# Macaron block: routed expert feed-forward layers around causal attention, with normalisation

A Trainium2 kernel in raw Bass, and a series of changes to it. Each change is traced through the code, then its result is given.

The kernel runs phases that each open a block with one instruction queue per engine, ordered by counting semaphores. `token_stats` walks 16 blocks of four 128-token tiles: sync loads into four `x_row` slots, the vector engine takes mean and variance, Pool computes the roots with `pow`, the vector engine writes the normalised `xn`, and the tensor engine transposes and projects it. Its `vare`, `bn`, `xn`, `xn_t` and PSUM buffers have two slots, so a writer must wait for the reader of two blocks earlier. `attention` pipelines 32 batches in turns of 12 steps, with four `qs`, `kb` and `vp` slots; batch parts travel through the DRAM buffers `qkd`, and the sync and scalar queues load `kb` and `qs` from there. Each engine waits on counts computed from the batch index, and `dma_count` converts a batch number into a DMA semaphore value.

## The inputs

The reference program's inputs, by name, type and shape:

~~~text
L0_attn_batch: float32 [32, 256, 128]
L0_attn_W_qkv: float32 [128, 384]
L0_attn_u_qkv: float32 [384]
L0_attn_sigma_qkv: float32 [1]
L0_attn_W_proj: float32 [128, 128]
L0_attn_u_proj: float32 [128]
L0_attn_sigma_proj: float32 [1]
L0_ffn_waff: float32 [8, 128]
L0_ffn_W1: float32 [8, 128, 512]
L0_ffn_b1: float32 [8, 512]
L0_ffn_W2: float32 [8, 512, 128]
L0_ffn_b2: float32 [8, 128]
L0_ffn_affinity_threshold: float32 []
~~~

## The kernel

This version passes the check below. Parts that the changes do not touch are left out, as marked.

~~~python
import numpy as np
import concourse.bass as bass
from concourse import mybir
from contextlib import ExitStack
F32 = mybir.dt.float32
BF16 = mybir.dt.bfloat16
I32 = mybir.dt.int32
ALU = mybir.AluOpType
ACT = mybir.ActivationFunctionType
AX = mybir.AxisListType
P = 128
D = 128
E, F = 8, 512
FC = F // P
B, S = 32, 256
TPB = S // P
T = B * S
NT = T // P
G = E + 1
NS = NT + G - 1
U = 8
BANK = 512
NSX = NS + U
XW = D + 4
H, HD = 16, 8
HP = H // 2
NQ = 4
ROWS = 96
MAGIC = 1.5 * 2 ** 23
LN_EPS = 1e-5
TIE = -1e-37
def ds(start, n):
    return bass.ds(start, n)
class Mem:
    def __init__(self, nc, ctx):
        self.nc, self.ctx, self.sems = nc, ctx, []
        ctx.callback(self.clear)
# ... lines 38 to 46 left out
    def sb(self, name, shape, dt=F32):
        return self.ctx.enter_context(self.nc.sbuf_tensor(name, shape, dt))
    def ps(self, name, shape, dt=F32):
        size = int(np.prod(shape[1:]))
        whole = self.ctx.enter_context(self.nc.psum_tensor(name, [P, -(-size // BANK) * BANK], dt))
        out = whole[:, 0:size]
        return out if len(shape) == 2 else out.rearrange("p (a b) -> p a b", a=shape[1])
    def sem(self, name):
        sem = self.ctx.enter_context(self.nc.semaphore(name))
        self.sems.append(sem.num)
        return sem
class Steps:
    def __init__(self, engine, sem):
        self.engine, self.sem, self.n = engine, sem, 0
    def step(self, ins):
        self.n += 1
        ins.then_inc(self.sem, 1)
        self.engine.wait_ge(self.sem, self.n)
def preamble(nc, m, io, c):
    ctx = ExitStack()
    with ctx:
# ... lines 68 to 100 left out
        N_SMALL = 10
        parts = (slice(0, 3 * D), slice(3 * D, 4 * D))
        @blk.sync
        def _(sp):
            for dst, src in [
                (waff_n[:, :], io["waff"]),
                (b1_chunks[:, :], io["b1"].rearrange("e (c p) -> (e c) p", p=P)),
                (b2_rows[:, :], io["b2"]),
                (w_raw[:, parts[0]], io["wqkv"]),
                (w_raw[:, parts[1]], io["wproj"]),
                (u_row[:, parts[0]], io["uqkv"].partition_broadcast(P)),
                (u_row[:, parts[1]], io["uproj"].partition_broadcast(P)),
                (sig[:, 0:1], io["sqkv"].partition_broadcast(P)),
                (sig[:, 1:2], io["sproj"].partition_broadcast(P)),
                (c.thr[:, :], io["thr"].partition_broadcast(P)),
            ]:
                sp.dma_start(dst, src).then_inc(w_in, 16)
            sp.dma_start(c.w2[:, 0:E, :, :], io["w2"].rearrange("e (c p) d -> p e c d", p=P)).then_inc(w_ffn, 16)
            sp.dma_start(c.w1[:, 0:E, :], io["w1"].rearrange("e d f -> d e f")).then_inc(w_ffn, 16)
            sp.wait_ge(filled, 3)
            sp.wait_ge(const_split, 3)
            for r in range(3):
                sp.dma_start(c.cst[r:r + 1, :, :], const_parts[:, r, :].unsqueeze(1)).then_inc(parts_out, 16)
            sp.wait_ge(parts_out, 16 * 3)
            sp.wait_ge(w_ffn, 32)
        @blk.gpsimd
        def _(pool):
# ... lines 128 to 155 left out
            g.affine_select(out=c.mask[:, :, :], in_=c.mask[:, :, :], compare_op=ALU.is_ge, fill=-3e38,
                            base=0, pattern=[[0, 4], [-1, P]], channel_multiplier=1).then_inc(made, 1)
            for k in range(NQ):
                g.memset(c.vp[k][:, :, :, HD + 1:32], 0.0).then_inc(blank, 1)
                g.memset(c.vp[k][:, :, :, HD:HD + 1], 1.0).then_inc(blank, 1)
# ... lines 161 to 167 left out
        def _(act):
            act.wait_ge(selected, 1)
            for k in range(NQ):
                nc.scalar.activation(c.kb[k][ROWS:P, :, :, :], sel[ROWS:P, :].unsqueeze(1).unsqueeze(3).to_broadcast([P - ROWS, HP, 2, S]),
                                     ACT.Copy).then_inc(minus, 1)
            act.wait_ge(b1_t, 1)
            act.wait_ge(filled, 3)
            nc.scalar.activation(gelu_b1[:, :].rearrange("p (e w) -> p e w", e=E)[:, :, 0:E * FC:E],
                                 pm[0][:, 0:E * FC].rearrange("p (e f) -> p e f", e=E), ACT.Gelu).then_inc(b1_g, 1)
            nc.scalar.activation(c.b1t[:, 0:E, :], pm[0][:, 0:E * FC].rearrange("p (e f) -> p e f", e=E), ACT.Copy).then_inc(b1_kept, 1)
        @blk.tensor
        def _(pe):
            pe.wait_ge(w_in, 16 * N_SMALL)
            pe.wait_ge(early, 5)
            nc.tensor.transpose(pm[0][:, 0:E * FC], b1_chunks[:, :], c.ident[0:E * FC, 0:E * FC]).then_inc(b1_t, 1)
            nc.tensor.transpose(pm[1][:, 0:E], waff_n[:, :], c.ident[0:E, 0:E]).then_inc(small_t, 1)
            pe.wait_ge(ask, 1)
            nc.tensor.matmul(pm[1][:, 16:16 + E], c.ones[:, :], sq[:, :], start=True, stop=True).then_inc(told, 1)
            pe.wait_ge(ask, 2)
            nc.tensor.matmul(pm[4][:, 0:2], c.ones[:, :], col[:, 2:4], start=True, stop=True).then_inc(told, 1)
            pe.wait_ge(ask, 3)
            for w in range(2):
                last = nc.tensor.matmul(pm[5][:, parts[w]], v_bc[w][:, :], w_raw[:, parts[w]], start=True, stop=True)
            last.then_inc(told, 1)
            pe.wait_ge(ask, 4)
            nc.tensor.matmul(pm[4][:, 0:2], c.ones[:, :], col[:, 2:4], start=True, stop=True).then_inc(told, 1)
            pe.wait_ge(b1_g, 1)
            pe.wait_ge(w_ffn, 32)
            for n in range(E * FC):
                last = nc.tensor.matmul(pm[2][0:E, 0:D], gelu_b1[:, n * E:(n + 1) * E], c.w2[:, n // FC, n % FC, :],
                                        start=(n == 0), stop=(n == E * FC - 1))
            last.then_inc(k_done, 1)
            pe.wait_ge(ask, 5)
            nc.tensor.matmul(pm[3][0:G, 0:D], c.ones[0:E, 0:G], b2_rows[:, :], start=True, stop=True).then_inc(told, 1)
        @blk.vector
        def _(dve):
# ... lines 204 to 206 left out
            v.tensor_reduce(sel[:, :], pick[:, :, :], axis=AX.X, op=ALU.add).then_inc(selected, 1)
            for k in range(NQ):
                v.memset(c.kb[k][0:ROWS, :, :, :].bitcast(F32), 0.0).then_inc(minus, 1)
                v.memset(c.qs[k][ROWS:P, :, :].bitcast(F32), 0.0).then_inc(minus, 1)
# ... lines 211 to 260 left out
            dve.wait_ge(told, 5)
            s.step(v.tensor_tensor(const_rows[:, :], pm[3][0:G, 0:D], own_rows[:, :], ALU.subtract))
            for r in range(3):
                rows = const_rows if r == 0 else rest_rows
                s.step(v.tensor_copy(const_parts[:, r, :], rows[:, :]))
                v.tensor_tensor(rest_rows[:, :], rows[:, :], const_parts[:, r, :], ALU.subtract).then_inc(const_split, 1)
                dve.wait_ge(const_split, r + 1)
def token_stats(nc, m, io, c, x_dram):
    ctx = ExitStack()
    with ctx:
        t = Mem(nc, ctx)
        TS = 4
        NB = NT // TS
        NX = 4
        x_row = [t.sb(f"ts_x{k}", [P, TS, XW]) for k in range(NX)]
        bn = t.sb("ts_bn", [P, 2, TS, 6])
        vare = t.sb("ts_vare", [P, 2, TS, 2])
        powers = t.sb("ts_powers", [P, TS, 2])
        xn = [t.sb(f"ts_xn{k}", [P, TS, D]) for k in range(2)]
        xn_t = [t.sb(f"ts_xnt{k}", [P, TS * P]) for k in range(2)]
        p_t = [t.ps(f"ts_pt{k}", [P, TS * P]) for k in range(2)]
        p_n = [t.ps(f"ts_pn{k}", [P, TS, E]) for k in range(2)]
        x_in = [t.sem(f"ts_in{k}") for k in range(NX)]
        x_out = [t.sem(f"ts_out{k}") for k in range(NX)]
        pad, bn_done, mv_done, var_done, rstd, xnorm_done, xn_done, tr, tr_out, num, num_out = (
            t.sem(f"ts_{n}") for n in "pad bn mv var rstd xnorm xn tr tro num numo".split())
        passed = t.sem("ts_passed")
        blk = ctx.enter_context(nc.Block())
        x_v = x_dram.rearrange("(b k p) d -> p b k d", k=TS, p=P)
        row_v = io["rows"].rearrange("(b k p) w -> p b k w", k=TS, p=P)
        def wait(eng, s, n):
            if not isinstance(n, int) or n > 0:
                eng.wait_ge(s, n)
        def run(eng, step):
            for k in range(NX):
                step(k, k, k == 0, False)
            with eng.Fori(1, NB // NX - 1) as i:
                for k in range(NX):
                    step(i * NX + k, k, False, False)
            for k in range(NX):
                step(NB - NX + k, k, False, k == NX - 1)
        @blk.sync
        def _(sp):
            def load(b, k, first, last):
                if not isinstance(b, int) or b >= NX:
                    sp.wait_ge(x_out[k], (b - k) * (16 // NX))
                    sp.sem_inc(passed, 1)
                    sp.wait_ge(xn_done, (b - (NX - 1)) * TS)
                    sp.sem_inc(passed, 1)
                    sp.wait_ge(xnorm_done, b - (NX - 1))
                    sp.sem_inc(passed, 1)
                sp.dma_start(x_row[k][:, :, 0:D], x_v[:, ds(b, 1), :, :]).then_inc(x_in[k], 16)
            run(sp, load)
        @blk.gpsimd
        def _(pool):
            g = nc.gpsimd
            g.memset(powers[:, :, 0:1], -0.5).then_inc(pad, 1)
            g.memset(powers[:, :, 1:2], 0.5).then_inc(pad, 1)
            for k in range(NX):
                g.memset(x_row[k][:, :, D + 3:XW], 0.0).then_inc(pad, 1)
            pool.wait_ge(pad, NX + 2)
            def roots(b, k, first, last):
                pool.wait_ge(var_done, b + 1)
                g.tensor_tensor(x_row[k][:, :, D + 1:D + 3], vare[:, k % 2, :, :], powers[:, :, :], ALU.pow).then_inc(rstd, 1)
                pool.wait_ge(rstd, b + 1)
                g.tensor_tensor(c.xnorm[:, ds(b * TS, TS)], x_row[k][:, :, D + 1], x_row[k][:, :, D + 2], ALU.mult).then_inc(xnorm_done, 1)
            run(pool, roots)
        @blk.scalar
        def _(act):
            act.wait_ge(pad, NX + 2)
            def numbers(b, k):
                act.wait_ge(num, b + 1)
                nc.scalar.activation(c.num[:, ds(b * TS, TS), :], p_n[k % 2][:, :, :], ACT.Copy).then_inc(num_out, 1)
            def step(b, k, first, last):
                act.wait_ge(rstd, b + 1)
                act.dma_start(row_v[:, ds(b, 1), :, :], x_row[k][:, :, :]).then_inc(x_out[k], 16)
                act.wait_ge(tr, b * TS + TS)
                nc.scalar.activation(xn_t[k % 2][:, :], p_t[k % 2][:, :], ACT.Copy).then_inc(tr_out, 1)
                if not first:
                    numbers(b - 1, (k - 1) % NX)
                if last:
                    numbers(b, k)
            run(act, step)
            for k in range(NX):
                act.wait_ge(x_out[k], 16 * (NB // NX))
        @blk.vector
        def _(dve):
            v = nc.vector
            def stats(b, k):
                q = k % 2
                dve.wait_ge(x_in[k], b * (16 // NX) + (16 - k * (16 // NX)))
                for j in range(TS):
                    v.bn_stats(bn[:, q, j, :], x_row[k][:, j, 0:D]).then_inc(bn_done, 1)
                dve.wait_ge(bn_done, b * TS + TS)
                dve.sem_inc(passed, 1)
                for j in range(TS):
                    v.bn_aggr(x_row[k][:, j, D:D + 2], bn[:, q, j, :]).then_inc(mv_done, 1)
                dve.wait_ge(mv_done, b * TS + TS)
                v.tensor_copy(vare[:, q, :, 1], x_row[k][:, :, D + 1])
                v.tensor_scalar(vare[:, q, :, 0], x_row[k][:, :, D + 1], LN_EPS, None, ALU.add).then_inc(var_done, 1)
            def norm(b, k):
                dve.wait_ge(rstd, b + 1)
                wait(dve, tr, (b - 1) * TS)
                for j in range(TS):
                    v.tensor_scalar(xn[k % 2][:, j, :], x_row[k][:, j, 0:D], x_row[k][:, j, D:D + 1],
                                    x_row[k][:, j, D + 1:D + 2], ALU.subtract, ALU.mult).then_inc(xn_done, 1)
            def step(b, k, first, last):
                if first:
                    stats(b, k)
                if not last:
                    stats(b + 1, (k + 1) % NX)
                norm(b, k)
            run(dve, step)
        @blk.tensor
        def _(pe):
            def project(b, k):
                q = k % 2
                pe.wait_ge(tr_out, b + 1)
                wait(pe, num_out, b - 1)
                for j in range(TS):
                    last = nc.tensor.matmul(p_n[q][:, j, :], xn_t[q][:, j * P:(j + 1) * P], c.waff_t[:, :],
                                            start=True, stop=True)
                last.then_inc(num, 1)
            def step(b, k, first, last):
                q = k % 2
                for j in range(TS):
                    pe.wait_ge(xn_done, b * TS + (j + 1))
                    nc.tensor.transpose(p_t[q][:, j * P:(j + 1) * P], xn[q][:, j, :], c.ident[:, :]).then_inc(tr, 1)
                if not first:
                    project(b - 1, (k - 1) % NX)
                if last:
                    project(b, k)
            run(pe, step)
def consts(nc, m):
    class C:
        pass
    c = C()
    c.ident, c.ones = m.sb("ident", [P, P]), m.sb("ones", [P, P])
    c.identb, c.onesb, c.tri = (m.sb(n, [P, P], BF16) for n in ("identb", "onesb", "tri"))
    c.tie = m.sb("tie", [P, TPB, S])
    c.mask = m.sb("mask", [P, 4, P], BF16)
    c.iota, c.part, c.tile1, c.down = m.sb("iota", [P, P]), m.sb("part", [P, 1]), m.sb("tile1", [P, NT]), m.sb("down", [P, E])
    c.w1, c.w2 = m.sb("w1", [P, G, F]), m.sb("w2", [P, G, FC, D])
    c.b1t = m.sb("b1t", [P, G, FC])
    c.cst = m.sb("cst", [P, G, D], BF16)
    c.waff_t, c.wnorm, c.thr = m.sb("waff_t", [P, E]), m.sb("wnorm", [P, E]), m.sb("thr", [P, 1])
    c.wq, c.wk, c.wv, c.wproj = (m.sb(n, [P, D]) for n in ("wq", "wk", "wv", "wproj"))
    c.num, c.xnorm = m.sb("num", [P, NT, E]), m.sb("xnorm", [P, NT])
    c.qs = [m.sb(f"qs{k}", [P, HP, S], BF16) for k in range(NQ)]
    c.kb = [m.sb(f"kb{k}", [P, HP, 2, S], BF16) for k in range(NQ)]
    c.vp = [m.sb(f"vp{k}", [P, TPB, H, 32]) for k in range(NQ)]
    c.gidx, c.sidx = m.sb("gidx", [P, NSX], I32), m.sb("sidx", [P, NSX], I32)
    c.eid = m.sb("eid", [1, NSX], I32)
    return c
def route(nc, m, c, tag):
    ctx = ExitStack()
    with ctx:
        t = Mem(nc, ctx)
        def sb(name, shape, dt=F32):
            return t.sb(f"{tag}_{name}", shape, dt)
        def sem(name):
            return t.sem(f"{tag}_{name}")
        GT = G * NT
        den = sb("den", [P, NT, E])
        AHEAD = 2 * TPB
# ... lines 426 to 436 left out
        ends, count, tiles, tile_end, start, shift = (sb(n, [P, G]) for n in ("ends", "count", "tiles", "tend", "start", "shift"))
        place, slot, row, colp = sb("place", [P, GT]), sb("slot", [P, NT]), sb("row", [P, NT]), sb("colp", [P, NT])
        eid_f = [sb(f"eidf{k}", [P, NSX]) for k in range(2)]
        NR = 4
# ... lines 441 to 451 left out
        sum_ask, sum_got, e_ask, e_got = sem("sum_ask"), sem("sum_got"), sem("e_ask"), sem("e_got")
        hot_done, cut, tr, tr_out, row_b, ranked = (sem(n) for n in ("hot", "cut", "tr", "tro", "rowb", "ranked"))
        taken_done, counted, copied = sem("taken_done"), sem("counted"), sem("copied")
        s_done, onehot, put, inv = (sem(n) for n in ("s_done", "onehot", "put", "inv"))
        blk = ctx.enter_context(nc.Block())
        ROW_CREDIT = 2
        HB = GT // 2
        @blk.gpsimd
        def _(pool):
            nc.gpsimd.memset(both[:, NT:NT + AHEAD, :], 0.0).then_inc(made, 1)
            for k in range(2):
                nc.gpsimd.memset(batch_t[k][:, :], 0.0).then_inc(made, 1)
            nc.gpsimd.memset(zero[:, :], 0.0).then_inc(made, 1)
            nc.gpsimd.memset(one_row[:, :], 1.0).then_inc(made, 1)
            nc.gpsimd.memset(c.gidx[:, NS:NSX], 0).then_inc(made, 1)
            nc.gpsimd.memset(c.sidx[:, NS:NSX], 0).then_inc(made, 1)
        @blk.scalar
        def _(act):
            act.wait_ge(e_ask, 1)
            nc.scalar.activation(cell[:, 2:3], cell[:, 1:2], ACT.Exp, scale=-1.0).then_inc(e_got, 1)
            act.wait_ge(hot_done, 1)
            act.wait_ge(made, 7)
            for b in range(2):
                nc.scalar.activation(batch_s[b][:, :, :], both[:, b * TPB:(b + 1) * TPB, :], ACT.Copy).then_inc(cut, 1)
            with act.Fori(0, B // 2) as i:
                for k in range(2):
                    b = i * 2 + k
                    act.wait_ge(tr, b * 4 + 4)
                    act.wait_ge(row_b, b + 1)
                    nc.scalar.activation(batch_t[k][0:E, :], ps_t[k][0:E, :], ACT.Copy).then_inc(tr_out, 1)
                    nc.scalar.activation(batch_s[k][:, :, :], both[:, ds(b * TPB + 2 * TPB, TPB), :], ACT.Copy).then_inc(cut, 1)
        @blk.tensor
        def _(pe):
            pe.wait_ge(sum_ask, 1)
            nc.tensor.matmul(ps_sum[:, :], c.ones[:, :], cell[:, 0:1], start=True, stop=True).then_inc(sum_got, 1)
            pe.sem_inc(row_b, ROW_CREDIT)
            def as_rows(b, k):
                pe.wait_ge(cut, b + 1)
                for w in range(2):
                    for j in range(TPB):
                        nc.tensor.transpose(ps_t[k][0:E, w * S + j * P:w * S + (j + 1) * P],
                                            batch_s[k][:, j, w * E:(w + 1) * E], c.ident[:, :]).then_inc(tr, 1)
            as_rows(0, 0)
            with pe.Fori(0, B // 2) as i:
# ... lines 496 to 511 left out
            nc.tensor.matmul(ps_inv[:, :], zero[:, 0:P], zero[:, :], start=True, stop=False, skip_group_check=True)
            pe.sem_inc(put, 2 * NR)
            with pe.Fori(0, NT // NR // 2) as i:
                for k in range(2):
# ... lines 516 to 521 left out
        def _(dve):
            v = nc.vector
            s = Steps(dve, vs)
            def bc(col, shape, axis):
                return col.unsqueeze(axis).to_broadcast(shape)
# ... lines 527 to 537 left out
            dve.wait_ge(sum_got, 1)
            v.scalar_tensor_tensor(cell[:, 1:2], ps_sum[:, :], 1.0 / (T * E), c.thr[:, :], ALU.mult, ALU.subtract).then_inc(e_ask, 1)
            dve.wait_ge(e_got, 1)
            s.step(v.tensor_scalar(cell[:, 3:4], cell[:, 2:3], 1.0, None, ALU.add))
# ... lines 542 to 612 left out
def experts(nc, m, io, c, tag, y_dram):
    ctx = ExitStack()
    with ctx:
        t = Mem(nc, ctx)
        def sem(name):
            return t.sem(f"{tag}_{name}")
        NU = NS // 2
        NR, NN, NX, NB = 8, 8, 3, 4
        NORM, TURN, FETCH, BEND = 4, 3, 4, 3
        IDS = 8
# ... lines 623 to 637 left out
        def wait(eng, s, n):
            if n > 0:
                eng.wait_ge(s, n)
# ... lines 641 to 647 left out
        def _(pool):
            def gather(j):
                s = (j // 2) % NR
                pool.indirect_dma_start(x_row[s][:, j % 2, :], None, rows,
                                        bass.IndirectOffsetOnAxis(ap=c.gidx[:, j:j + 1], axis=0)).then_inc(x_in[s], 16)
            for j in range(2 * NR):
                gather(j)
            for j in range(NS):
                s = (j // 2) % NR
                if j % 2 == 0:
                    pool.wait_ge(y_done, j // 2 + 1)
                pool.indirect_dma_start(y_dram, bass.IndirectOffsetOnAxis(ap=c.sidx[:, j:j + 1], axis=0),
                                        y_row[s][:, j % 2, :], None, bounds_check=T - 1, oob_is_err=False).then_inc(y_out[s], 16)
                if j + 2 * NR < NS:
                    gather(j + 2 * NR)
        @blk.sync
        def _(sp):
            for k in range(NR):
                sp.wait_ge(y_out[k], 32 * len(range(k, NU, NR)))
        @blk.scalar
        def _(act):
            a = nc.scalar
            def turn_x(i):
                act.wait_ge(x_tr, 2 * i + 2)
                wait(act, up, 2 * (i - NX) + 2)
                a.activation(xn_t[i % NX][:, :, :], ps_x[i % 2], ACT.Copy).then_inc(x_tr_out, 1)
            def bend(j, e):
                act.wait_ge(up, j + 1)
                wait(act, down, j - NB + 1)
                for f in range(FC):
                    last = a.activation(hid_t[j % NB][:, f, :], ps_h[j % NB][:, f, :], ACT.Gelu,
                                        bias=c.b1t[:, ds(e, 1), f])
                last.then_inc(gelu, 1)
            for i in range(-TURN, NU):
                if i + TURN < NU:
                    turn_x(i + TURN)
                for j in (2 * i + BEND, 2 * i + 1 + BEND):
                    if 0 <= j < NS:
                        if j % IDS == 0:
                            e = experts_of(act, j)
                        bend(j, e[j % IDS])
        @blk.tensor
        def _(pe):
            te = nc.tensor
            def turn_x(i):
                wait(pe, x_tr_out, i - 1)
                for j in (2 * i, 2 * i + 1):
                    pe.wait_ge(xn_done, j + 1)
                    te.transpose(ps_x[i % 2][:, j % 2, :], xn[j % NN][:, :], c.ident[:, :]).then_inc(x_tr, 1)
            def expand(j):
                pe.wait_ge(x_tr_out, j // 2 + 1)
# ... lines 699 to 724 left out
        def _(dve):
            v = nc.vector
            def norm(j):
                s = (j // 2) % NR
                if j % 2 == 0:
                    dve.wait_ge(x_in[s], 32 * (j // 2 // NR + 1))
                wait(dve, x_tr, j - NN + 1)
                x = x_row[s]
                v.tensor_scalar(xn[j % NN][:, :], x[:, j % 2, 0:D], x[:, j % 2, D:D + 1], x[:, j % 2, D + 1:D + 2],
                                ALU.subtract, ALU.mult).then_inc(xn_done, 1)
            def fetch(j, e):
                wait(dve, up, j - NB + 1)
                v.tensor_copy(w1_own[j % NB][:, :], c.w1[:, ds(e, 1), :].rearrange("p a f -> p (a f)")).then_inc(w1_done, 1)
            def finish(i):
                s = i % NR
                dve.wait_ge(down, 2 * i + 2)
                wait(dve, y_out[s], 32 * (i // NR))
                v.scalar_tensor_tensor(y_row[s][:, :, :], ps_y[i % 2], 0.5, x_row[s][:, :, 0:D], ALU.mult, ALU.add).then_inc(y_done, 1)
            for i in range(-NORM, NU):
                for j in (2 * i, 2 * i + 1):
                    if j + 2 * NORM < NS:
                        norm(j + 2 * NORM)
                    if 0 <= j + FETCH < NS:
                        if (j + FETCH) % IDS == 0:
                            e = experts_of(dve, j + FETCH)
                        fetch(j + FETCH, e[(j + FETCH) % IDS])
                if i >= 0:
                    finish(i)
def attention(nc, m, io, c, x_dram):
    ctx = ExitStack()
    with ctx:
# ... lines 756 to 759 left out
        PER_CG = 4
        NP = 12
        RING = 12
        LAG = 4
        QUERY_TILES = [[(1, 7)], [(1, 8)], [(1, 9)], [(1, 10)], [(1, 11)], [(2, 0)],
                       [(2, 1)], [(2, 2)], [(2, 3)], [(2, 4)], [(2, 5)], [(2, 6)]]
        SCALE = HD ** -0.5
# ... lines 767 to 783 left out
        qkd = [nc.dram_tensor(f"at_qkd{k}", (6 * P, S), BF16, kind="Internal").ap() for k in range(2)]
        xa_in, xr_in, row_out = ([sem(f"{n}{k}") for k in range(2)] for n in ("xa_in", "xr_in", "row_out"))
        qk_in, m_in = ([sem(f"{n}{k}") for k in range(NQ)] for n in ("qk_in", "m_in"))
        part_out = [sem(f"part_out{k}") for k in range(2)]
        (zeroed, mv1, bnd1, var1, rstd1, xn_done, xt_tr, xt_out, qk_mm, a_done, r_done, b_done, part_done,
         v_mm, v_out, pre_done, maxed, cuts, mp_done, mt_tr, mt_out, main_done, exped, masked, pv_done, ot_out,
         otr, rd, on_done, ont_tr, ont_out, proj_mm, x2_done, bnd2, mv2, var2, rstd2, xn2_done, x2t_tr, x2t_out, num_mm,
         num_out) = (sem(n) for n in (
             "zeroed mv1 bnd1 var1 rstd1 xn_done xt_tr xt_out qk_mm a_done r_done b_done part_done "
             "v_mm v_out pre_done maxed cuts mp_done mt_tr mt_out main_done exped masked pv_done ot_out "
             "otr rd on_done ont_tr ont_out proj_mm x2_done bnd2 mv2 var2 rstd2 xn2_done x2t_tr x2t_out num_mm "
             "num_out").split())
        xnorm_done = sem("xnorm")
        passed = sem("passed")
        NZ = 2 + 3
        blk = ctx.enter_context(nc.Block())
        x_v = x_dram.rearrange("(b k p) d -> p b k d", k=TPB, p=P)
        row_v = io["rows"].rearrange("(b k p) w -> p b k w", k=TPB, p=P)
        def wait(eng, s, n, most=None):
            if isinstance(n, int):
                n = n if most is None else min(n, most)
                if n <= 0:
                    return
            eng.wait_ge(s, n)
        def dma_count(b, slots, each=1):
            return lambda k: b * (16 * each // slots) + (16 * each - (k % slots) * (16 * each // slots))
        def turns(turn):
            for b in range(-4, NQ):
                turn(b, b % NQ, lambda o, b=b: 0 <= b + o < B)
            yield
            for b in range(B - NQ, B + 2):
                turn(b, b % NQ, lambda o, b=b: 0 <= b + o < B)
            yield
        def run(eng, turn):
            emit = turns(turn)
            next(emit)
            with eng.Fori(1, B // NQ - 1) as i:
                for k in range(NQ):
                    turn(i * NQ + k, k, lambda o: True)
            next(emit)
        @blk.sync
        def _(sp):
            sp.wait_ge(zeroed, NZ)
            def turn(b, k, has):
                if has(4):
                    wait(sp, xn_done, (b + 3) * TPB)
                    sp.dma_start(xa[k % 2][:, :, 0:D], x_v[:, ds(b + 4, 1), :, :]).then_inc(xa_in[k % 2], 16)
                if has(0):
                    wait(sp, x2_done, b - 1)
                    sp.dma_start(xr[k % 2][:, :, :], x_v[:, ds(b, 1), :, :]).then_inc(xr_in[k % 2], 16)
                if has(3):
                    n, q, h = b + 3, (k + 3) % NQ, (k + 1) % 2
                    wait(sp, part_done, n + 1)
                    sp.sem_inc(passed, 1)
                    wait(sp, main_done, (n - NQ + 1) * NP)
                    sp.sem_inc(passed, 1)
                    wait(sp, qk_in[(q + 2) % NQ], dma_count(n - 2, NQ, 12)(q + 2))
                    for r in range(2):
                        sp.dma_start(qkd[h][6 * 64 * r:6 * 64 * (r + 1), :].rearrange("(t w) n -> w t n", t=6),
                                     part[h][64 * r:64 * r + 64, :, :]).then_inc(part_out[h], 16)
                    wait(sp, part_out[h], dma_count(n, 2, 2)(h))
                    src = qkd[h].rearrange("(a g) n -> a g n", g=HP)
                    for r in range(2):
                        for row, size in ((0, 24), (24, 16), (40, 8)):
                            to, k0 = 48 * r + row, 48 * (r + 1) - size
                            sp.dma_start(kb[q][to:to + size, :, r, :], src[k0:k0 + size, :, :]).then_inc(qk_in[q], 16)
                if has(-2):
                    wait(sp, rstd2, b - 1)
                    sp.dma_start(row_v[:, ds(b - 2, 1), :, :], x2[k % 2][:, :, :]).then_inc(row_out[k % 2], 16)
            run(sp, turn)
            for k in range(2):
                sp.wait_ge(row_out[k], 16 * (B // 2))
        @blk.gpsimd
        def _(pool):
# ... lines 858 to 863 left out
            def turn(b, k, has):
                for u in range(NP):
                    if has(0):
                        wait(pool, exped, b * NP + (u + 1))
                        pool.sem_inc(passed, 1)
                        n = 4 if u % 3 == 2 else 2
                        tile = pt[u % RING][:, :].rearrange("p (h q) -> p h q", h=n)[:, :, 0:P]
# ... lines 871 to 878 left out
                    if u == 5 and has(3):
                        q = (k + 1) % 2
                        wait(pool, b_done, b + 4)
                        g.tensor_tensor(part[q][:, 2:4, :], rest[q][:, :].rearrange("p (a n) -> p a n", a=2), part[q][:, 1:5:3, :],
                                        ALU.subtract).then_inc(part_done, 1)
                    if u == 5 and has(1):
                        n, q = b + 1, (k + 1) % 2
                        wait(pool, maxed, (n + 1) * NP)
                        pool.sem_inc(passed, 1)
                        flat = mx[q][:, :, :, :].rearrange("p j r g -> p j (r g)")
                        g.tensor_copy(mp[q][:, :, 0, :], flat).then_inc(cuts, 1)
                        wait(pool, cuts, n * 3 + 1)
                        g.tensor_tensor(nr[q][:, :, :], flat, mp[q][:, :, 0, :], ALU.subtract).then_inc(cuts, 1)
                        wait(pool, cuts, n * 3 + 2)
                        pool.sem_inc(passed, 1)
                        g.tensor_copy(mp[q][:, :, 1, :], nr[q][:, :, :]).then_inc(cuts, 1)
                        wait(pool, cuts, n * 3 + 3)
                        g.tensor_tensor(mp[q][:, :, 2, :], nr[q][:, :, :], mp[q][:, :, 1, :], ALU.subtract).then_inc(mp_done, 1)
                    if u == 8 and has(4):
                        wait(pool, var1, b + 5)
# ... lines 899 to 901 left out
        def _(act):
            a = nc.scalar
            act.wait_ge(zeroed, NZ)
            def turn(b, k, has):
                for u in range(NP):
                    if has(0):
                        wait(act, main_done, b * NP + (u + 1))
                        wait(act, pv_done, (b - 1) * PER_CG + (u // 3 + 1))
                        a.activation(pt[u % RING][:, :], pm[u % 2], ACT.Exp, scale=SCALE).then_inc(exped, 1)
                    if u == 0 and has(3):
                        wait(act, xt_tr, (b + 4) * TPB)
                        a.activation(xt[(k + 1) % 2][:, :], mi[0][:, 0:S], ACT.Copy).then_inc(xt_out, 1)
                    if u == 3 and has(-2):
                        wait(act, x2t_tr, (b - 1) * TPB)
                        a.activation(x2t[k % 2][:, :], mi[1][:, 0:S], ACT.Copy).then_inc(x2t_out, 1)
                    if u == 2 and has(3):
                        h = (k + 1) % 2
                        wait(act, qk_mm, b + 4)
                        wait(act, part_out[h], dma_count(b + 1, 2, 2)(h))
                        a.activation(part[h][:, 0:6:5, :], mi[0].rearrange("p (a n) -> p a n", a=2), ACT.Copy).then_inc(a_done, 1)
                    if u == 6 and has(-2):
                        wait(act, num_mm, b - 1)
                        a.activation(c.num[:, ds((b - 2) * TPB, TPB), :], mi[0][:, 0:TPB * E].rearrange("p (j e) -> p j e", e=E),
                                     ACT.Copy).then_inc(num_out, 1)
                    if u == 4 and has(-1):
                        wait(act, pv_done, b * PER_CG)
                        wait(act, otr, b - 2)
                        a.activation(ot[(k - 1) % 2][:, :, :].rearrange("p g q -> p (g q)"), po[(k - 1) % 2],
                                     ACT.Copy).then_inc(ot_out, 1)
                    if u == 4 and has(3):
                        h = (k + 1) % 2
                        wait(act, r_done, b + 4)
                        a.activation(part[h][:, 1:5:3, :], rest[h][:, :].rearrange("p (a n) -> p a n", a=2), ACT.Copy).then_inc(b_done, 1)
                    if u == 5 and has(3):
                        wait(act, v_mm, b + 4)
                        wait(act, pv_done, b * PER_CG)
                        a.activation(vp[(k + 3) % NQ][:, :, :, 0:HD].rearrange("p j h d -> p (j h) d"),
                                     mi[0][:, 0:TPB * D].rearrange("p (h d) -> p h d", d=HD), ACT.Copy).then_inc(v_out, 1)
                    if u == 7 and has(-1):
                        wait(act, ont_tr, b)
                        a.activation(ont[(k - 1) % 2][:, :], mi[1][:, 0:S], ACT.Copy).then_inc(ont_out, 1)
                    if u == 8 and has(1):
                        q = (k + 1) % NQ
                        wait(act, mt_tr, b + 2)
                        wait(act, m_in[(q - 2) % NQ], dma_count(b - 1, NQ)(q - 2))
                        a.activation(mt[q % 2][:, :], mi[0].bitcast(BF16)[0:3 * H, 0:S], ACT.Copy).then_inc(mt_out, 1)
                        wait(act, mt_out, b + 2)
                        act.dma_start(qs[q][ROWS:ROWS + 6, :, :], mt[q % 2][:, :].unsqueeze(1)).then_inc(m_in[q], 16)
                    if u >= 9 and has(3):
                        n, q, h = b + 3, (k + 3) % NQ, (k + 1) % 2
                        if u == 9:
                            wait(act, main_done, (n - NQ + 1) * NP)
                            wait(act, part_out[h], dma_count(n, 2, 2)(h))
                        src = qkd[h].rearrange("(a g) n -> a g n", g=HP)
                        row, size = ((0, 24), (24, 16), (40, 8))[u - 9]
                        for r in range(2):
                            to = 48 * r + row
                            act.dma_start(qs[q][to:to + size, :, :], src[48 * r:48 * r + size, :, :]).then_inc(qk_in[q], 16)
            run(act, turn)
        @blk.tensor
        def _(pe):
            te = nc.tensor
            def turn(b, k, has):
                def scores_by_query(o, v):
                    n, s, out = b + o, (k + o) % NQ, pp[v % 2]
                    if v == 0:
                        wait(pe, qk_in[s], dma_count(n, NQ, 12)(s))
                    wait(pe, maxed, n * NP + (v - 1))
                    if v < 4:
                        for w in range(2):
                            te.matmul(out[:, w * S:(w + 1) * S], qs[s][0:ROWS, 2 * v + w, 0:P], kb[s][0:ROWS, 2 * v + w, :, 0:P],
                                      start=(w == 0), stop=False, skip_group_check=True)
                        te.matmul(out, c.identb[:, :], c.mask[:, :, :].rearrange("p a q -> p (a q)"),
                                  start=False, stop=True, skip_group_check=True).then_inc(pre_done, 1)
                    else:
                        te.matmul(out, qs[s][0:ROWS, v - 4, P:S], kb[s][0:ROWS, v - 4, :, :].rearrange("p r q -> p (r q)"),
                                  start=True, stop=False, skip_group_check=True)
                        te.matmul(out.rearrange("p (r q) -> p r q", r=2)[:, :, P:S], c.identb[:, :], c.mask[:, 0:2, :],
                                  start=False, stop=True, skip_group_check=True).then_inc(pre_done, 1)
                def scores_by_key(u):
                    s, out, quad, w = k, pm[u % 2], u // 3, u % 3
                    g, r = 4 * (quad // 2), quad % 2
                    if u == 0:
                        wait(pe, m_in[s], dma_count(b, NQ)(s))
                    wait(pe, exped, b * NP + (u - 1))
                    if w < 2:
                        for i in range(2):
                            last = te.matmul(out[:, i * S:(i + 1) * S], kb[s][:, g + 2 * w + i, r, 0:P], qs[s][:, g + 2 * w + i, :],
                                             start=True, stop=True)
                    else:
                        for j in range(4):
                            last = te.matmul(out[:, j * P:(j + 1) * P], kb[s][:, g + j, r, P:S],
                                             qs[s][:, g + j, P:S], start=True, stop=True)
                    last.then_inc(main_done, 1)
                def times_v(n, s, quad):
                    half, r = quad // 2, quad % 2
                    out, values = po[s % 2], vp[s][:, :, :, :].rearrange("p j h w -> p j (h w)")
                    if quad == 0:
# ... lines 1000 to 1012 left out
                def small(u):
                    if u == 0 and has(3):
                        wait(pe, xn_done, (b + 4) * TPB)
                        wait(pe, mt_out, b + 1)
                        if isinstance(b, int):
                            wait(pe, v_out, b + 3)
                        for j in range(TPB):
                            te.transpose(mi[0][:, j * P:(j + 1) * P], xn[(k + 1) % 2][:, j, :], c.ident[:, :]).then_inc(xt_tr, 1)
                    if u == 3 and has(-2):
                        wait(pe, xn2_done, (b - 1) * TPB)
# ... lines 1023 to 1028 left out
                    if u == 6 and has(-2):
                        wait(pe, x2t_out, b - 1)
                        wait(pe, v_out, b + 4, B)
                        pe.sem_inc(passed, 1)
                        for j in range(TPB):
                            last = te.matmul(mi[0][:, j * E:(j + 1) * E], x2t[k % 2][:, j * P:(j + 1) * P], c.waff_t[:, :],
# ... lines 1035 to 1061 left out
                    if u == 8 and has(1):
                        wait(pe, mp_done, b + 2)
                        wait(pe, v_out, b + 4, B)
                        wait(pe, num_out, b - 1)
                        pe.sem_inc(passed, 1)
                        for j in range(TPB):
                            last = te.transpose(mi[0].bitcast(BF16)[0:3 * H, j * P:(j + 1) * P],
                                                mp[(k + 1) % 2][:, j, :, :].rearrange("p t h -> p (t h)"), c.identb[:, :])
                        last.then_inc(mt_tr, 1)
                for u in range(NP):
# ... lines 1072 to 1078 left out
                    if u < LAG and (u - LAG) % 3 == 2 and has(-1):
                        times_v(b - 1, (k - 1) % NQ, (NP - LAG + u) // 3)
                    small(u)
            run(pe, turn)
        @blk.vector
        def _(dve):
            v = nc.vector
            def spread(x, bns, bnd):
                for j in range(TPB):
                    v.bn_stats(bns[:, j, :], x[:, j, 0:D]).then_inc(bnd, 1)
            def statistics(n, x, bns, var, bnd, mv, done, keep):
                for j in range(TPB):
                    wait(dve, bnd, n * TPB + (j + 1))
                    dve.sem_inc(passed, 1)
                    v.bn_aggr(x[:, j, D:D + 2], bns[:, j, :]).then_inc(mv, 1)
                wait(dve, mv, n * TPB + TPB)
# ... lines 1095 to 1097 left out
            def normalise(out, x, done):
                for j in range(TPB):
                    v.tensor_scalar(out[:, j, :], x[:, j, 0:D], x[:, j, D:D + 1], x[:, j, D + 1:D + 2],
                                    ALU.subtract, ALU.mult).then_inc(done, 1)
            def turn(b, k, has):
                for u in range(NP):
# ... lines 1104 to 1122 left out
                    if u == 3 and has(3):
# ... lines 1124 to 1126 left out
                        v.tensor_tensor(rest[h][:, :].rearrange("p (a n) -> p a n", a=2), mi[0].rearrange("p (a n) -> p a n", a=2), part[h][:, 0:6:5, :],
                                        ALU.subtract).then_inc(r_done, 1)
                    if u == 5 and has(-1):
                        q = (k - 1) % 2
# ... lines 1131 to 1158 left out
def macaron(nc, io, out):
    ctx = ExitStack()
    with ctx:
        m = Mem(nc, ctx)
        c = consts(nc, m)
        io["rows"] = nc.dram_tensor("rows", (T, XW), F32, kind="Internal").ap()
        x1 = nc.dram_tensor("x1", (T, D), F32, kind="Internal").ap()
# ... lines 1166 to 1172 left out
_INS = {
# ... lines 1174 to 1187 left out
def kernel(**inputs):
# ... lines 1189 to 1192 left out
    for short, (name, shape) in _INS.items():
        a = np.ascontiguousarray(inputs[name]).reshape(shape)
        arrays[f"in_{short}_dram"] = a
        io[short] = nc.dram_tensor(f"in_{short}_dram", shape, mybir.dt.from_np(a.dtype), kind="ExternalInput").ap()
    out = nc.dram_tensor("out_0_dram", (T, D), F32, kind="ExternalOutput").ap()
# ... lines 1198 to 1201 left out
~~~

## The check

Each version is built for the chip and then run in the instruction-level simulator with its race detector on. The run must end, and the outputs must be finite and agree with the reference within bounds. A version can fail by a data race (a PSUM bank conflict among them), a semaphore race, a deadlock, NaN or inf, wrong values, a read of memory that it has not written, or a refusal by the build. The simulator fills memory that was never written with NaN and refuses most reads of bytes that still belong to an earlier tile.

## Change 1, to the kernel above

~~~diff
--- before.py
+++ after.py
@@ -323,6 +323,12 @@
                 pool.wait_ge(var_done, b + 1)
                 g.tensor_tensor(x_row[k][:, :, D + 1:D + 3], vare[:, k % 2, :, :], powers[:, :, :], ALU.pow).then_inc(rstd, 1)
                 pool.wait_ge(rstd, b + 1)
+                pool.sem_inc(passed, 1)
+                wait(pool, tr, (b - 1) * TS)
+                pool.sem_inc(passed, 1)
+                for j in range(TS):
+                    g.tensor_scalar(xn[k % 2][:, j, :], x_row[k][:, j, 0:D], x_row[k][:, j, D:D + 1],
+                                    x_row[k][:, j, D + 1:D + 2], ALU.subtract, ALU.mult).then_inc(xn_done, 1)
                 g.tensor_tensor(c.xnorm[:, ds(b * TS, TS)], x_row[k][:, :, D + 1], x_row[k][:, :, D + 2], ALU.mult).then_inc(xnorm_done, 1)
             run(pool, roots)
         @blk.scalar
@@ -358,18 +364,8 @@
                 dve.wait_ge(mv_done, b * TS + TS)
                 v.tensor_copy(vare[:, q, :, 1], x_row[k][:, :, D + 1])
                 v.tensor_scalar(vare[:, q, :, 0], x_row[k][:, :, D + 1], LN_EPS, None, ALU.add).then_inc(var_done, 1)
-            def norm(b, k):
-                dve.wait_ge(rstd, b + 1)
-                wait(dve, tr, (b - 1) * TS)
-                for j in range(TS):
-                    v.tensor_scalar(xn[k % 2][:, j, :], x_row[k][:, j, 0:D], x_row[k][:, j, D:D + 1],
-                                    x_row[k][:, j, D + 1:D + 2], ALU.subtract, ALU.mult).then_inc(xn_done, 1)
             def step(b, k, first, last):
-                if first:
-                    stats(b, k)
-                if not last:
-                    stats(b + 1, (k + 1) % NX)
-                norm(b, k)
+                stats(b, k)
             run(dve, step)
         @blk.tensor
         def _(pe):
@@ -947,14 +943,13 @@
                         a.activation(mt[q % 2][:, :], mi[0].bitcast(BF16)[0:3 * H, 0:S], ACT.Copy).then_inc(mt_out, 1)
                         wait(act, mt_out, b + 2)
                         act.dma_start(qs[q][ROWS:ROWS + 6, :, :], mt[q % 2][:, :].unsqueeze(1)).then_inc(m_in[q], 16)
-                    if u >= 9 and has(3):
-                        n, q, h = b + 3, (k + 3) % NQ, (k + 1) % 2
-                        if u == 9:
+                    if u in (9, 10) and has(3):
+                        n, q, h, r = b + 3, (k + 3) % NQ, (k + 1) % 2, u - 9
+                        if r == 0:
                             wait(act, main_done, (n - NQ + 1) * NP)
                             wait(act, part_out[h], dma_count(n, 2, 2)(h))
                         src = qkd[h].rearrange("(a g) n -> a g n", g=HP)
-                        row, size = ((0, 24), (24, 16), (40, 8))[u - 9]
-                        for r in range(2):
+                        for row, size in ((0, 24), (24, 16), (40, 8)):
                             to = 48 * r + row
                             act.dma_start(qs[q][to:to + size, :, :], src[48 * r:48 * r + size, :, :]).then_inc(qk_in[q], 16)
             run(act, turn)
~~~

The change moves the normalisation in `token_stats` from the vector engine's `norm` to the Pool engine's `roots`, reduces the vector engine's step to `stats(b, k)`, and regroups the scalar queue's `qs` loads by half. Two things are to be checked: whether each write of `vare[:, q]` follows Pool's `pow` read two blocks earlier, and whether the regrouped loads fill the same `qs` rows and keep the `qk_in` count.

`vare[:, q]` with `q = k % 2` serves every second block. `stats` writes it with `v.tensor_copy` and `v.tensor_scalar`; Pool's `pow` reads it and increments `rstd`. Before the diff, `norm(b, k)` ran `dve.wait_ge(rstd, b + 1)` between the `stats` of block b + 1 and that of block b + 2. That line is deleted, and `stats` now waits on `x_in[k]`, `bn_done` and `mv_done` only. The last two are the vector engine's own counts. The first four loads wait for nothing, and later loads wait only for work of blocks up to b - 4.

In block 2 the vector queue reaches `mv_done` 12 and writes `vare[:, 0]`. Pool's `pow` of block 0 follows `var_done` 1 and may still be reading the same bytes. No semaphore orders that write after that read, which is a data race on `vare`.

The `qs` loads hold: `r` is 0 at `u` 9 and 1 at `u` 10, filling rows 0 to 47 and 48 to 95. Six DMAs still add 96 to `qk_in[q]`.

Verdict: it fails with a data race.

Result: the version failed with a data race.

~~~text
RaceCondition: Single-core race (core 0)
WRITE(ts_vare) without proper synchronization with prior op READ(ts_vare) which is Pool instruction #45, but this WRITE is only synchronized with Pool instructions through #38.
Prior Instruction I-433 :  PL TensorTensor wait:S[ts_var]>=1 out=[dt.float32@ts_x0_set+129:[[528, 128], [132, 4], [1, 2]]] in=[dt.float32@ts_vare_set:[[16, 128], [1, 8]], dt.float32@ts_powers_set:[[8, 128], [1, 8]]] op=AluOpType.pow  update:S[ts_rstd]++1
Current Instruction I-805 : DVE TensorCopy wait:S[ts_mv]>=12 out=[dt.float32@ts_vare_set+1:[[16, 128], [2, 4]]] in=[dt.float32@ts_x2_set+129:[[528, 128], [132, 4]]] 
~~~

## Change 2, to the kernel above

~~~diff
--- before.py
+++ after.py
@@ -323,6 +323,10 @@
                 pool.wait_ge(var_done, b + 1)
                 g.tensor_tensor(x_row[k][:, :, D + 1:D + 3], vare[:, k % 2, :, :], powers[:, :, :], ALU.pow).then_inc(rstd, 1)
                 pool.wait_ge(rstd, b + 1)
+                wait(pool, tr, (b - 1) * TS)
+                for j in range(TS):
+                    g.tensor_scalar(xn[k % 2][:, j, :], x_row[k][:, j, 0:D], x_row[k][:, j, D:D + 1],
+                                    x_row[k][:, j, D + 1:D + 2], ALU.subtract, ALU.mult).then_inc(xn_done, 1)
                 g.tensor_tensor(c.xnorm[:, ds(b * TS, TS)], x_row[k][:, :, D + 1], x_row[k][:, :, D + 2], ALU.mult).then_inc(xnorm_done, 1)
             run(pool, roots)
         @blk.scalar
@@ -355,21 +359,13 @@
                 dve.sem_inc(passed, 1)
                 for j in range(TS):
                     v.bn_aggr(x_row[k][:, j, D:D + 2], bn[:, q, j, :]).then_inc(mv_done, 1)
+                wait(dve, rstd, b - 1)
+                dve.sem_inc(passed, 1)
                 dve.wait_ge(mv_done, b * TS + TS)
                 v.tensor_copy(vare[:, q, :, 1], x_row[k][:, :, D + 1])
                 v.tensor_scalar(vare[:, q, :, 0], x_row[k][:, :, D + 1], LN_EPS, None, ALU.add).then_inc(var_done, 1)
-            def norm(b, k):
-                dve.wait_ge(rstd, b + 1)
-                wait(dve, tr, (b - 1) * TS)
-                for j in range(TS):
-                    v.tensor_scalar(xn[k % 2][:, j, :], x_row[k][:, j, 0:D], x_row[k][:, j, D:D + 1],
-                                    x_row[k][:, j, D + 1:D + 2], ALU.subtract, ALU.mult).then_inc(xn_done, 1)
             def step(b, k, first, last):
-                if first:
-                    stats(b, k)
-                if not last:
-                    stats(b + 1, (k + 1) % NX)
-                norm(b, k)
+                stats(b, k)
             run(dve, step)
         @blk.tensor
         def _(pe):
@@ -947,14 +943,13 @@
                         a.activation(mt[q % 2][:, :], mi[0].bitcast(BF16)[0:3 * H, 0:S], ACT.Copy).then_inc(mt_out, 1)
                         wait(act, mt_out, b + 2)
                         act.dma_start(qs[q][ROWS:ROWS + 6, :, :], mt[q % 2][:, :].unsqueeze(1)).then_inc(m_in[q], 16)
-                    if u >= 9 and has(3):
-                        n, q, h = b + 3, (k + 3) % NQ, (k + 1) % 2
-                        if u == 9:
+                    if u in (9, 10) and has(3):
+                        n, q, h, r = b + 3, (k + 3) % NQ, (k + 1) % 2, u - 9
+                        if r == 0:
                             wait(act, main_done, (n - NQ + 1) * NP)
                             wait(act, part_out[h], dma_count(n, 2, 2)(h))
                         src = qkd[h].rearrange("(a g) n -> a g n", g=HP)
-                        row, size = ((0, 24), (24, 16), (40, 8))[u - 9]
-                        for r in range(2):
+                        for row, size in ((0, 24), (24, 16), (40, 8)):
                             to = 48 * r + row
                             act.dma_start(qs[q][to:to + size, :, :], src[48 * r:48 * r + size, :, :]).then_inc(qk_in[q], 16)
             run(act, turn)
~~~

The change moves the normalisation in `token_stats` from the vector engine to Pool's `roots`, adds a wait on `rstd` inside `stats`, and regroups the scalar queue's `qs` loads by half. Two things are to be checked: whether `wait(dve, rstd, b - 1)` keeps `vare[:, q]` intact until Pool has read it without closing a cycle, and whether Pool's wait on `tr` protects `xn[k % 2]` from early overwriting.

Pool increments `rstd` once per `pow`, so `wait(dve, rstd, b - 1)` is met when blocks 0 to b - 2 have been read. The previous reader of `vare[:, q]` is block b - 2, and both writes of `vare` stand after the wait. For blocks 0 and 1 the value is not positive and there is no earlier reader. `pow` of block b - 2 needs `var_done` b - 1, which `stats` of block b - 2 has already given. Ahead of it on Pool stands block b - 3's wait for transposes through block b - 5. Apart from block b's own load and the vector queue's own counts, each wait is for an earlier block, and that load waits for blocks up to b - 4, so no cycle closes.

Each block adds 4 to `tr`, so `wait(pool, tr, (b - 1) * TS)` means blocks 0 to b - 2 are transposed. Those include the last reader of `xn[k % 2]`, block b - 2. Pool's inputs are ready too: `pool.wait_ge(rstd, b + 1)` covers the root in column `D + 1`, and `var_done` follows the vector queue's `mv_done` wait for the mean in column `D`.

The regrouped `qs` loads still number six and cover rows 0 to 95.

Verdict: it passes the check.

Result: the version passed the check.

## Change 3, to the kernel above

~~~diff
--- before.py
+++ after.py
@@ -947,14 +947,13 @@
                         a.activation(mt[q % 2][:, :], mi[0].bitcast(BF16)[0:3 * H, 0:S], ACT.Copy).then_inc(mt_out, 1)
                         wait(act, mt_out, b + 2)
                         act.dma_start(qs[q][ROWS:ROWS + 6, :, :], mt[q % 2][:, :].unsqueeze(1)).then_inc(m_in[q], 16)
-                    if u >= 9 and has(3):
-                        n, q, h = b + 3, (k + 3) % NQ, (k + 1) % 2
-                        if u == 9:
+                    if u in (9, 10) and has(3):
+                        n, q, h, r = b + 3, (k + 3) % NQ, (k + 1) % 2, u - 9
+                        if r == 0:
                             wait(act, main_done, (n - NQ + 1) * NP)
                             wait(act, part_out[h], dma_count(n, 2, 2)(h))
                         src = qkd[h].rearrange("(a g) n -> a g n", g=HP)
-                        row, size = ((0, 24), (24, 16), (40, 8))[u - 9]
-                        for r in range(2):
+                        for row, size in ((0, 24), (24, 16), (40, 8)):
                             to = 48 * r + row
                             act.dma_start(qs[q][to:to + size, :, :], src[48 * r:48 * r + size, :, :]).then_inc(qk_in[q], 16)
             run(act, turn)
~~~

The change issues the scalar queue's six `qs` loads per batch in `attention` as three at `u` 9 and three at `u` 10, grouped by half `r`, instead of two at each of three steps. Two things are to be checked: whether the waits on `main_done` and `part_out` still precede every load, and whether rows covered and `qk_in[q]` increments match what `dma_count` expects.

At `u` 9, `r` is 0, and the scalar queue runs `wait(act, main_done, (n - NQ + 1) * NP)` and the `part_out[h]` wait, then issues three loads. The three loads at `u` 10 follow on the same queue. `has(3)` depends on the batch alone, so both steps issue or neither does. The `main_done` value n - 3 times 12 covers batch n - 4, the last reader of slot `q`. `h` equals n mod 2, so `dma_count(n, 2, 2)(h)` is 32 for each use of that half, which is both of sync's stores into `qkd[h]`. Every load therefore follows both waits.

For each `r` the sizes 24, 16 and 8 start at rows 0, 24 and 40 of a 48-row half, so the halves fill rows 0 to 47 and 48 to 95, with sources `src[48 * r:48 * r + size, :, :]` as before the diff. Six DMAs add 96 to `qk_in[q]` and sync's six `kb` loads add 96. `dma_count(n, NQ, 12)(s)` asks for 192 per use of the slot, and sync waits for the same count of batch n - 2 before it stores into `qkd[h]` again, so the counts match.

Verdict: it passes the check.

Result: the version passed the check.
